# A change to a kernel

A Trainium2 kernel in raw Bass. Each change is traced through the code before it is run; then its result is given, and at the end why.

## The inputs

From the reference program:

~~~python
kernel_name = 'mk_seq_preln_d1_jaxref_r8_2ebc8a'
_drawn_inputs = setup_inputs
def setup_inputs(seed: int=0):
    np.random.seed(seed)
    _w = jnp.asarray
    def _L0_attn_setup():
        import jax, jax.numpy as jnp
        import numpy as np
        HIDDEN = 256
        N_HEADS = 16
        HEAD_DIM = HIDDEN // N_HEADS
        def rotate_half(x):
            x1, x2 = jnp.split(x, 2, axis=-1)
            return jnp.concatenate([-x2, x1], axis=-1)
        key = jax.random.key(seed)
        k0, k1, k2, k3, k4 = jax.random.split(key, 5)
        B, S = (1, 256)
        scale = 1.0 / np.sqrt(HIDDEN)
        return {'hidden_states': jax.random.normal(k0, (B, S, HIDDEN), dtype=jnp.float32), 'Wq': jax.random.normal(k1, (HIDDEN, HIDDEN), dtype=jnp.float32) * scale, 'Wk': jax.random.normal(k2, (HIDDEN, HIDDEN), dtype=jnp.float32) * scale, 'Wv': jax.random.normal(k3, (HIDDEN, HIDDEN), dtype=jnp.float32) * scale, 'Wo': jax.random.normal(k4, (HIDDEN, HIDDEN), dtype=jnp.float32) * scale, 'gate': jnp.zeros((1, N_HEADS, 1, 1), dtype=jnp.float32)}
    _L0_attn_in = _L0_attn_setup()
    def _L0_ffn_setup():
        import jax, jax.numpy as jnp
        import numpy as np
        B, S, D, H = (4, 256, 256, 1024)
        def fwht(x):
            orig_shape = x.shape
            n = orig_shape[-1]
            x = x.reshape(-1, n)
            h = 1
            while h < n:
                xb = x.reshape(-1, n // (2 * h), 2, h)
                a = xb[:, :, 0, :]
                b = xb[:, :, 1, :]
                x = jnp.stack([a + b, a - b], axis=2).reshape(-1, n)
                h *= 2
            scale = jnp.asarray(1.0 / np.sqrt(n), dtype=x.dtype)
            return (x * scale).reshape(orig_shape)
        key = jax.random.key(seed)
        kx, k1, k2, k3 = jax.random.split(key, 4)
        x = jax.random.normal(kx, (B, S, D), dtype=jnp.float32)
        W1 = jax.random.normal(k1, (H, D), dtype=jnp.float32) * (1.0 / np.sqrt(D))
        W2 = jax.random.normal(k2, (D, H), dtype=jnp.float32) * (1.0 / np.sqrt(H))
        W3 = jax.random.normal(k3, (H, D), dtype=jnp.float32) * (1.0 / np.sqrt(D))
        return {'x': x, 'W1': W1, 'W2': W2, 'W3': W3}
    _L0_ffn_in = _L0_ffn_setup()
    _d = {'L0_attn_hidden_states': _L0_attn_in['hidden_states'], 'L0_attn_Wq': _L0_attn_in['Wq'], 'L0_attn_Wk': _L0_attn_in['Wk'], 'L0_attn_Wv': _L0_attn_in['Wv'], 'L0_attn_Wo': _L0_attn_in['Wo'], 'L0_attn_gate': _L0_attn_in['gate'], 'L0_ffn_W1': _L0_ffn_in['W1'], 'L0_ffn_W2': _L0_ffn_in['W2'], 'L0_ffn_W3': _L0_ffn_in['W3']}
    _x0 = _d['L0_attn_hidden_states']
    _d['L0_attn_hidden_states'] = jax.random.normal(jax.random.fold_in(jax.random.key(seed), 1), (4, 256, 256), dtype=_x0.dtype)
    del _x0
    return _d
def setup_inputs(seed=0):
    import zlib
    import numpy as np
    out = dict(_drawn_inputs(seed))
    spreads = {'L0_attn_gate': (0.0, 2.0)}
    factors = {}
    for name, (base, spread) in spreads.items():
        noise = np.random.default_rng([zlib.crc32(name.encode()), seed]).standard_normal(out[name].shape)
        drawn = base * np.exp(spread * noise) if base else spread * noise
        out[name] = jnp.asarray(drawn.astype(out[name].dtype))
    for name, factor in factors.items():
        out[name] = (out[name] * factor).astype(out[name].dtype)
    return out
~~~

## The kernel

This version passes the check below. Parts that the changes do not touch are left out, as marked.

~~~python
from contextlib import ExitStack
import numpy as np
import concourse.bass as bass
from concourse import mybir
F32 = mybir.dt.float32
F32R = mybir.dt.float32r
ALU = mybir.AluOpType
ACT = mybir.ActivationFunctionType
AX = mybir.AxisListType
P = 128
NB, S, D = 4, 256, 256
NH, HD = 16, 16
FF = 1024
TT = S // P
DC = D // P
FC = FF // P
NG = NH // 4
HH = NH // DC
STRIP = 32
VW = HD + 1
MAXROW = 64
EPS = 1e-5
SCALE = HD ** -0.5
C_ID, C_HAD, C_COS, C_SIN, C_MASK = 0, P, 2 * P, 2 * P + S, 2 * P + 2 * S
NCONST = C_MASK + HH
# ... lines 26 to 40 left out
def build(nc, x, wqT, wkT, wvT, woT, gate, w1T, w3T, w2T, const, out):
    with ExitStack() as ctx:
# ... lines 43 to 48 left out
        score_bank = [bank("score_bank0"), bank("score_bank1")]
        exp_bank = [bank("exp_bank0"), bank("exp_bank1")]
        pv_bank = bank("pv_bank")
        misc_bank = [bank("misc_bank0"), bank("misc_bank1")]
        down_bank = bank("down_bank")
        xs = sb("xs", [P, NB, TT, D])
        cst = sb("cst", [P, NCONST])
        ident = cst[:, C_ID:C_ID + P]
        had = cst[:, C_HAD:C_HAD + P]
        cos2 = cst[:, C_COS:C_COS + S].unsqueeze(1).broadcast_to([P, 2, S])
        sin2 = cst[:, C_SIN:C_SIN + S].unsqueeze(1).broadcast_to([P, 2, S])
        mask = cst[:, C_MASK:C_MASK + HH].unsqueeze(2).broadcast_to([P, HH, VW])
        wide_raw = sb("wide_raw", [P, 2, DC, FF])
# ... lines 62 to 67 stand in the diff
        wqkv_lo = sb("wqkv_lo", [P, 3, DC, D], F32R)
        w13_hi = sb("w13_hi", [P, 2, DC, FF], F32R)
        w13_lo = sb("w13_lo", [P, 2, DC, FF], F32R)
        w2_hi = sb("w2_hi", [P, FC, D], F32R)
        w2_lo = sb("w2_lo", [P, FC, D], F32R)
        wo = sb("wo", [P, NG, D])
# ... lines 74 to 79 left out
        hT_hi = sb("hT_hi", [P, DC, S], F32R)
        hT_lo = sb("hT_lo", [P, DC, S], F32R)
        h2T_hi = sb("h2T_hi", [P, DC, S], F32R)
        h2T_lo = sb("h2T_lo", [P, DC, S], F32R)
        prod = sb("prod", [P, 4, 2, S])
# ... lines 85 to 88 left out
        feat = sb("feat", [P, DC, 2, S])
        q_stack = sb("q_stack", [P, NH, S], F32R)
        k_stack = sb("k_stack", [P, NH, S], F32R)
        v_strips = [sb("v_strips0", [P, TT, NH, STRIP]), sb("v_strips1", [P, TT, NH, STRIP])]
        kfT = sb("kfT", [P, TT, D])
        mem = sb("mem", [P, DC, HH, STRIP])
        rowmax = sb("rowmax", [P, TT, NH])
# ... lines 96 to 103 stand in the diff
        inv = sb("inv", [P, 2, STRIP])
        ginv = sb("ginv", [P, 2, STRIP])
        ginv_rows = wide_raw[0:4, 1, :, :]
# ... lines 107 to 118 left out
        (ln_stats, ln_mv, ln_ve, ln_rstd, ln_xn, hT_ps, hT_hi_s, hT_lo_s, h2T_ps, h2T_hi_s, h2T_lo_s) = [
            sem(n) for n in ("ln_stats ln_mv ln_ve ln_rstd ln_xn hT_ps hT_hi_s hT_lo_s h2T_ps h2T_hi_s h2T_lo_s").split()]
# ... lines 121 to 125 left out
        (score_ps, rowmax_s, maxT_ps, nm_hi_s, nm_lo_s, maxrow_in, exp_ps, prob_s, pv_group, att_sb, den_in, den_lin_in,
         inv_s, ginv_s, ginv_row, rden_in, norm_att, norm_lin, comb_s, wo_ps, x2_s) = [sem(n) for n in (
             "score_ps rowmax_s maxT_ps nm_hi_s nm_lo_s maxrow_in exp_ps prob_s pv_group att_sb den_in den_lin_in "
             "inv_s ginv_s ginv_row rden_in norm_att norm_lin comb_s wo_ps x2_s").split()]
# ... lines 130 to 136 stand in the diff
        LN_ORDER.append((1, 0))
        for r in ROUNDS:
# ... lines 139 to 142 left out
        LN = {key: n for n, key in enumerate(LN_ORDER)}
# ... lines 144 to 147 left out
        def _(sp):
            def xv(ap, b):
                return ap[b].rearrange("(t p) d -> p t d", p=P)
# ... lines 151 to 165 left out
            def load_stacks(b, c):
# ... lines 167 to 171 left out
                for m, stack, slots in ((0, q_stack, (0, 1, 0)), (1, k_stack, (0, 0, 1))):
                    for s, half in enumerate(slots):
                        sp.dma_start(stack[HD * s:HD * s + HD, HH * c:HH * c + HH, :].bitcast(F32),
                                     parts[b, half, c, m].rearrange("(h d) n -> d h n", d=HD)).then_inc(stack_in[c], 16)
            def load_max(b):
                for k, (t, ready) in enumerate(((nmT_hi, nm_hi_s), (nmT_lo, nm_lo_s))):
                    sp.wait_ge(ready, b + 1)
                    for tt in range(TT):
                        sp.dma_start(q_stack[MAXROW + k:MAXROW + k + 1, :, tt * P:tt * P + P].bitcast(F32),
# ... lines 181 to 186 stand in the diff
                    if r < 0:
                        load_stacks(0, 0)
                        load_stacks(0, 1)
                if has(r):
                    sp.wait_ge(lin_sb, 2 * (r + 1))
                    if r >= 1:
# ... lines 193 to 198 stand in the diff
                if has(r):
                    sp.wait_ge(att_sb, 2 * (r + 1))
# ... lines 201 to 229 stand in the diff
                act.dma_start(wo[STRIP * j:STRIP * j + HD, :, :],
                              woT.rearrange("(g j e) n -> j e g n", j=4, e=HD)[j]).then_inc(wo_in, 16)
            act.wait_ge(wqkv_in, 48)
            act.activation(wqkv_hi[:], wqkv_raw, ACT.Copy).then_inc(wqkv_hi_s, 1)
# ... lines 234 to 243 left out
            def evac_v(b):
                act.wait_ge(v_ps, b + 1)
                if b < 2:
                    act.wait_ge(v_const, 4)
                else:
                    act.wait_ge(pv_group, NG * (b - 1))
                act.activation(v_strips[b % 2][:, :, :, 0:HD],
                               misc_bank[0][:].rearrange("p t (h e) -> p t h e", e=HD), ACT.Copy).then_inc(v_sb, 1)
            def exp_elu(b):
                act.wait_ge(neg_s, b + 1)
                act.activation(elu, elu, ACT.Exp).then_inc(elu_s, 1)
            def evac_kfT(b):
                act.wait_ge(kfT_ps, b + 1)
# ... lines 257 to 279 stand in the diff
            def evac_att(b, u):
                act.wait_ge(pv_group, NG * b + 2 * u + 2)
                if b >= 1:
                    act.wait_ge(wo_ps, b)
                act.activation(att[:, 2 * u:2 * u + 2, :], pv_bank[:], ACT.Copy).then_inc(att_sb, 1)
            def evac_h2T(b):
                act.wait_ge(h2T_ps, b + 1)
# ... lines 287 to 352 stand in the diff
            pool.memset(wo[:], 0.0).then_inc(wo_zero, 1)
            pool.memset(q_stack[:].bitcast(F32), 0.0).then_inc(stack_zero, 1)
            def ln_power(n):
                if n == 0:
                    pool.wait_ge(mhalf_set, 1)
                pool.wait_ge(ln_ve, n + 1)
                if n >= 1:
                    pool.wait_ge(ln_xn, TT * n)
                pool.tensor_tensor(rstd[:], var_eps[:], mhalf[:], ALU.pow).then_inc(ln_rstd, 1)
            def rope_sums(b):
# ... lines 363 to 365 left out
                    pool.wait_ge(part_lo_s, b)
                pool.wait_ge(rope_prod, 4 * b + 2)
# ... lines 368 to 375 stand in the diff
                pool.tensor_tensor(hid_lo[:, n % 3, :], ffn_work[n % 3], hid_hi[:, n % 3, :].bitcast(F32),
                                   ALU.subtract).then_inc(hid_lo_s, 1)
            def norm_linear(b):
# ... lines 379 to 381 left out
                pool.tensor_tensor(v, v, rden[:, 1, :], ALU.mult).then_inc(norm_lin, 1)
            ln_power(0)
            ln_power(1)
            pool.memset(k_stack[:].bitcast(F32), 0.0).then_inc(k_zero, 1)
            pool.wait_ge(k_zero, 1)
# ... lines 387 to 405 stand in the diff
                dve.memset(v_strips[k][:], 0.0).then_inc(v_const, 1)
            dve.memset(mem[:], 0.0).then_inc(mem_zero, 1)
# ... lines 408 to 410 left out
            def ln_statistics(n):
# ... lines 412 to 440 left out
            def low_h2T(b):
                dve.wait_ge(h2T_hi_s, b + 1)
                dve.tensor_tensor(h2T_lo[:], misc_bank[0][:], h2T_hi[:].bitcast(F32), ALU.subtract).then_inc(h2T_lo_s, 1)
            def row_maxima(b, heads):
                for h in heads:
                    n = NH * b + h
                    dve.wait_ge(score_ps, n + 1)
# ... lines 448 to 462 stand in the diff
                    dve.wait_ge(parts_out, 32 * b)
                dve.tensor_tensor(part_lo[:], roped[:], part_hi[:].bitcast(F32), ALU.subtract).then_inc(part_lo_s, 1)
# ... lines 465 to 485 left out
            def normalise(b):
                dve.wait_ge(rden_in, 32 * (b + 1))
                dve.wait_ge(den_in, 16 * (b + 1))
                v = att[:].rearrange("p g n -> p (g n)")
                dve.tensor_tensor(v, v, rden[:, 0, :], ALU.mult).then_inc(norm_att, 1)
                dve.wait_ge(norm_att, b + 1)
                dve.wait_ge(norm_lin, b + 1)
                dve.tensor_tensor(att[:], att[:], lin, ALU.add).then_inc(comb_s, 1)
            def first_residual(b):
                dve.wait_ge(wo_ps, b + 1)
                dve.tensor_tensor(xs[:, b], xs[:, b], misc_bank[1][:], ALU.add).then_inc(x2_s, 1)
            def low_max(b):
# ... lines 498 to 513 stand in the diff
                if b == 0:
                    dve.wait_ge(gate_s, 3)
                else:
                    dve.wait_ge(ginv_s, 2 * b)
                dve.reciprocal(inv[:], den[:]).then_inc(inv_s, 1)
                dve.wait_ge(inv_s, b + 1)
                if b >= 1:
                    dve.wait_ge(ginv_row, 32 * b)
                for k in range(2):
                    dve.tensor_scalar(ginv[:, k, :], inv[:, k, :], gate2[:, k:k + 1], None, ALU.mult).then_inc(ginv_s, 1)
            def second_residual(b):
# ... lines 525 to 544 stand in the diff
            dve.wait_ge(wqkv_hi_s, 1)
            ln_normalise(0)
            dve.tensor_tensor(wqkv_lo[:], wqkv_raw, wqkv_hi[:].bitcast(F32), ALU.subtract).then_inc(wqkv_lo_s, 1)
# ... lines 548 to 598 stand in the diff
            def claim(bank):
                if bank.name in free:
                    pe.wait_ge(*free[bank.name])
                return bank
            def three(out_ap, lhs, rhs, start, stop, **kw):
                pe.matmul(out_ap, lhs[0], rhs[0], start=start, stop=False, **kw)
                pe.matmul(out_ap, lhs[0], rhs[1], start=False, stop=False, **kw)
                return pe.matmul(out_ap, lhs[1], rhs[0], start=False, stop=stop, **kw)
            def transpose_rows(n):
                which, b = LN_ORDER[n]
                done, reader = ((hT_ps, hT_lo_s), (h2T_ps, h2T_lo_s))[which - 1]
                if n == 0:
                    pe.wait_ge(const_in, 16)
                pe.wait_ge(ln_xn, TT * (n + 1))
                bank = claim(misc_bank[0])
                for c in range(DC):
                    for tt in range(TT):
# ... lines 616 to 644 stand in the diff
                    if h % HH == 0:
                        pe.wait_ge(stack_in[h // HH], 96 * (b + 1))
                    bank = claim(score_bank[h % 2])
                    for tt in range(TT):
                        mm = pe.matmul(bank[:, tt, :], q_stack[0:MAXROW, h, tt * P:tt * P + P], k_stack[0:MAXROW, h, :],
                                       start=True, stop=True)
                    mm.then_inc(score_ps, 1)
# ... lines 652 to 658 stand in the diff
                if h == 0:
                    pe.wait_ge(maxrow_in, 64 * (b + 1))
                bank = claim(exp_bank[h % 2])
                for tt in range(TT):
                    mm = pe.matmul(bank[:, tt, :], k_stack[:, h, tt * P:tt * P + P], q_stack[:, h, :],
                                   start=True, stop=True)
                mm.then_inc(exp_ps, 1)
                free[bank.name] = (prob_s, NH * b + h + 1)
            def product_v(b, g):
# ... lines 668 to 670 left out
                bank = claim(pv_bank) if g % 2 == 0 else pv_bank
                for tt in range(TT):
                    for j in range(4):
                        h = 4 * g + j
                        mm = pe.matmul(bank[STRIP * j:STRIP * j + STRIP, g % 2, :], v_strips[b % 2][:, tt, h, :],
# ... lines 676 to 682 stand in the diff
                    for c in range(DC):
# ... lines 684 to 689 stand in the diff
                for c in range(DC):
                    for tt in range(TT):
                        mm = pe.matmul(bank[:, c, 0:HH * VW], kfT[:, tt, c * P:c * P + P],
                                       v_strips[b % 2][:, tt, HH * c:HH * c + HH, 0:VW],
# ... lines 694 to 736 stand in the diff
                pe.wait_ge(hid_hi_s, n + 1)
                pe.wait_ge(hid_lo_s, n + 1)
                bank = claim(down_bank) if c == 0 else down_bank
                for tt in range(TT):
                    rows = slice(tt * P, tt * P + P)
                    mm = three(bank[:, tt, :], (hid_hi[:, n % 3, rows], hid_lo[:, n % 3, rows]),
                               (w2_hi[:, c, :], w2_lo[:, c, :]), c == 0 and tt == 0, c == FC - 1,
# ... lines 744 to 804 stand in the diff
    from concourse.bass_utils import run_bass_kernel_spmd
    def turned(w):
        return np.ascontiguousarray(np.asarray(w).T)
    gates = np.ascontiguousarray(np.repeat(np.asarray(L0_attn_gate).reshape(NG, 4).T.reshape(NH, 1), P // NH, axis=0))
# ... lines 809 to 821 left out
~~~

## The check

Each version is built for the chip and then run in the instruction-level simulator with its race detector on. The run must end, and the outputs must be finite and agree with the reference within bounds. A version can fail by a data race, a semaphore race, a deadlock, NaN or inf, wrong values, a read of memory that it has not written, or a refusal by the build. The simulator fills memory that was never written with NaN and refuses most reads of bytes that still belong to an earlier tile.

## Change 1, to the kernel above

~~~diff
--- before.py
+++ after.py
@@ -62,6 +62,7 @@
         narrow_raw = sb("narrow_raw", [P, 2048])
         wqkv_raw = narrow_raw[:, 0:3 * DC * D].rearrange("p (m c n) -> p m c n", m=3, c=DC)
         w2_raw = narrow_raw[:, :].rearrange("p (c n) -> p c n", c=FC)
+        w2_b = wide_raw[:, 1, :, :].rearrange("p c (k n) -> p (c k) n", n=D)
         rden = narrow_raw[:, :].rearrange("p (k n) -> p k n", k=2)
         ffn_work = [wide_raw[:, 0, 0, 256 * k:256 * k + 256] for k in range(3)]
         wqkv_hi = sb("wqkv_hi", [P, 3, DC, D], F32R)
@@ -96,8 +97,6 @@
         nmT_hi = sb("nmT_hi", [TT * NH, P], F32R)
         nmT_lo = sb("nmT_lo", [TT * NH, P], F32R)
         prob = sb("prob", [P, 8, TT, S])
-        w2_a = prob[:, 0:4, :, :].rearrange("p a b n -> p (a b) n")
-        w2_b = prob[:, 4:8, :, :].rearrange("p a b n -> p (a b) n")
         att = sb("att", [P, NG, S])
         lin = wide_raw[:, 0, 1, :].rearrange("p (g n) -> p g n", g=NG)
         den = sb("den", [P, 2, STRIP])
@@ -130,7 +129,12 @@
         (up_ps, tanh_s, gated_s, hid_s, hid_hi_s, hid_lo_s, down_ps, y_s, y_out) = [sem(n) for n in (
             "up_ps tanh_s gated_s hid_s hid_hi_s hid_lo_s down_ps y_s y_out").split()]
         block = ctx.enter_context(nc.Block())
-        ROUNDS = range(-1, NB + 1)
+        ROUNDS = range(-1, NB + 2)
+        LAST = FC * NB
+        def chunk(b, c):
+            return FC * b + c if 0 <= b < NB else None
+        def chunk_bank(n):
+            return (exp_bank if n % FC >= 6 else score_bank)[n % 2]
         def has(b):
             return 0 <= b < NB
         LN_ORDER = []
@@ -181,6 +185,9 @@
                                      t[tt * NH:tt * NH + NH, :].bitcast(F32)).then_inc(maxrow_in, 16)
             def den_rows(src, k, signal):
                 sp.dma_start(den[:, k, :], src[HD:P:STRIP].rearrange("p g n -> p (g n)")).then_inc(signal, 16)
+            def store(b):
+                sp.wait_ge(y_s, b + 1)
+                sp.dma_start(xv(out, b), xs[:, b]).then_inc(y_out, 16)
             for r in ROUNDS:
                 if has(r + 1):
                     write_parts(r + 1)
@@ -193,6 +200,8 @@
                         sp.wait_ge(inv_s, r)
                     den_rows(lin, 1, den_lin_in)
                     load_max(r)
+                if has(r - 2):
+                    store(r - 2)
                 if has(r) and has(r + 1):
                     load_stacks(r + 1, 0)
                     load_stacks(r + 1, 1)
@@ -201,29 +210,26 @@
                     den_rows(att, 0, den_in)
                     sp.wait_ge(ginv_s, 2 * (r + 1))
                     if r == 0:
-                        sp.wait_ge(w13_lo_s, 1)
+                        sp.wait_ge(w2_lo_s, 1)
                     else:
                         sp.wait_ge(rden_in, 32 * r)
                     for k in range(2):
                         sp.dma_start(ginv_rows[:, k, :], ginv[:, k, :]).then_inc(ginv_row, 16)
                     sp.wait_ge(ginv_row, 32 * (r + 1))
                     if r == 0:
-                        sp.wait_ge(had_ps, 4)
+                        sp.wait_ge(fly, 6)
                     else:
                         sp.wait_ge(norm_lin, r)
                         sp.wait_ge(norm_att, r)
                     for k in range(2):
                         sp.dma_start(rden[:, k, :],
                                      ginv_rows[:, k, :].unsqueeze(1).broadcast_to([4, STRIP, NG * S])).then_inc(rden_in, 16)
-                if has(r - 1):
-                    sp.wait_ge(y_s, r)
-                    sp.dma_start(xv(out, r - 1), xs[:, r - 1]).then_inc(y_out, 16)
             sp.wait_ge(y_out, 16 * NB)
             sp.wait_ge(parts_out, 32 * NB)
         @block.scalar
         def _(act):
+            act.dma_start(cst[:], const).then_inc(const_in, 16)
             act.dma_start(wqkv_raw[:, 2], wvT.rearrange("(c p) n -> p c n", p=P)).then_inc(wqkv_in, 16)
-            act.dma_start(cst[:], const).then_inc(const_in, 16)
             act.dma_start(gcol[:], gate).then_inc(gate_in, 16)
             act.wait_ge(wo_zero, 1)
             for j in range(4):
@@ -257,23 +263,20 @@
                 if b >= 1:
                     act.wait_ge(mem_ps, b)
                 act.activation(kfT[:], misc_bank[0][:], ACT.Copy).then_inc(kfT_sb, 1)
-            def evac_lin(b):
-                for u in range(2):
-                    act.wait_ge(lin_ps, 2 * b + u + 1)
-                    if b == 0:
-                        act.wait_ge(w13_lo_s, 1)
-                    else:
-                        act.wait_ge(comb_s, b)
-                    act.activation(lin[:, 2 * u:2 * u + 2, :], misc_bank[u][:], ACT.Copy).then_inc(lin_sb, 1)
+            def evac_lin(b, u):
+                act.wait_ge(lin_ps, 2 * b + u + 1)
+                if b == 0:
+                    act.wait_ge(w13_lo_s, 1)
+                else:
+                    act.wait_ge(comb_s, b)
+                act.activation(lin[:, 2 * u:2 * u + 2, :], misc_bank[u][:], ACT.Copy).then_inc(lin_sb, 1)
             def split_max(b):
                 act.wait_ge(maxT_ps, b + 1)
                 if b >= 1:
                     act.wait_ge(maxrow_in, 64 * b)
-                act.activation(nmT_hi[:], misc_bank[1][0:TT * NH, 0, 0:P], ACT.Copy, scale=-1.0).then_inc(nm_hi_s, 1)
+                act.activation(nmT_hi[:], pv_bank[0:TT * NH, 0, 0:P], ACT.Copy, scale=-1.0).then_inc(nm_hi_s, 1)
             def exp_head(b, h):
                 act.wait_ge(exp_ps, NH * b + h + 1)
-                if b == 0 and h == 0:
-                    act.wait_ge(w2_lo_s, 1)
                 if NH * b + h >= 8:
                     act.wait_ge(pv_group, (NH * b + h - 8) // 4 + 1)
                 act.activation(prob[:, h % 8], exp_bank[h % 2][:], ACT.Exp, scale=SCALE).then_inc(prob_s, 1)
@@ -287,66 +290,81 @@
                 if b >= 1:
                     act.wait_ge(up_ps, FC * b)
                 act.activation(h2T_hi[:], misc_bank[0][:], ACT.Copy).then_inc(h2T_hi_s, 1)
-            def ffn_tanh(b, c):
-                n = FC * b + c
+            def ffn_tanh(n):
                 act.wait_ge(up_ps, n + 1)
                 if n == 0:
                     act.wait_ge(w13_lo_s, 1)
                 if n >= 3:
                     act.wait_ge(hid_hi_s, n - 2)
                     act.wait_ge(hid_lo_s, n - 2)
-                act.activation(ffn_work[n % 3], score_bank[c % 2][:, 0, :], ACT.Tanh, scale=0.5).then_inc(tanh_s, 1)
-            def split_hid(b, c):
-                n = FC * b + c
+                act.activation(ffn_work[n % 3], chunk_bank(n)[:, 0, :], ACT.Tanh, scale=0.5).then_inc(tanh_s, 1)
+            def split_hid(n):
                 act.wait_ge(hid_s, n + 1)
                 if n >= 3:
                     act.wait_ge(down_ps, n - 2)
                 act.activation(hid_hi[:, n % 3, :], ffn_work[n % 3], ACT.Copy).then_inc(hid_hi_s, 1)
+            def ffn_step(n):
+                if n is not None:
+                    if n < LAST:
+                        ffn_tanh(n)
+                    if 1 <= n <= LAST:
+                        split_hid(n - 1)
             def split_wide():
                 act.wait_ge(w13_in, 32)
                 act.activation(w13_hi[:], wide_raw[:], ACT.Copy).then_inc(w13_hi_s, 1)
-            def prepare_w2():
+            def gate_exponential():
                 act.wait_ge(gate_in, 16)
                 act.activation(gexp[:], gcol[:], ACT.Exp, scale=-1.0).then_inc(gate_exp, 1)
-                for u, src in enumerate((score_bank[0], score_bank[1], exp_bank[0], exp_bank[1])):
-                    act.wait_ge(had_ps, u + 1)
-                    act.activation(w2_a[:, 2 * u:2 * u + 2, :], src[:], ACT.Copy, scale=1.0 / 64).then_inc(had_sb, 1)
+            def evac_hadamard(u):
+                act.wait_ge(had_ps, u + 1)
+                act.activation(w2_raw[:, 2 * u:2 * u + 2, :], score_bank[u % 2][:], ACT.Copy, scale=1.0 / 64).then_inc(had_sb, 1)
+            def split_w2():
                 act.wait_ge(fly, 6)
                 act.activation(w2_hi[:], w2_b, ACT.Copy).then_inc(w2_hi_s, 1)
             evac_hT(0)
             for r in ROUNDS:
                 if has(r + 1):
+                    evac_v(r + 1)
+                ffn_step(chunk(r - 2, 6))
+                if has(r + 1):
                     split_parts(r + 1)
-                    evac_v(r + 1)
                 if r < 0:
                     split_wide()
-                if has(r):
-                    evac_lin(r)
+                    gate_exponential()
+                if has(r):
+                    evac_lin(r, 0)
+                ffn_step(chunk(r - 2, 7))
+                if has(r):
                     split_max(r)
+                    evac_lin(r, 1)
                 if has(r - 1):
                     evac_h2T(r - 1)
-                    for c in range(4):
-                        ffn_tanh(r - 1, c)
-                        split_hid(r - 1, c)
+                ffn_step(chunk(r - 1, 0))
+                ffn_step(chunk(r - 1, 1))
                 for g in range(NG):
                     if has(r):
-                        for h in range(4 * g, 4 * g + 4):
-                            exp_head(r, h)
-                        if g == 2:
+                        exp_head(r, 4 * g)
+                        exp_head(r, 4 * g + 1)
+                    ffn_step(chunk(r - 1, 2 + g))
+                    if r == 0:
+                        evac_hadamard(g)
+                    if has(r):
+                        exp_head(r, 4 * g + 2)
+                        exp_head(r, 4 * g + 3)
+                    if g == 0 and has(r + 1):
+                        exp_elu(r + 1)
+                    if g == 2:
+                        if has(r):
                             evac_att(r, 0)
-                    if has(r - 1):
-                        ffn_tanh(r - 1, 4 + g)
-                        split_hid(r - 1, 4 + g)
-                    if g == 1 and has(r + 1):
-                        exp_elu(r + 1)
+                        if has(r + 1):
+                            evac_kfT(r + 1)
                 if has(r):
                     evac_att(r, 1)
-                if has(r + 1):
-                    evac_kfT(r + 1)
                 if has(r + 2):
                     evac_hT(r + 2)
-                if r < 0:
-                    prepare_w2()
+                if r == 0:
+                    split_w2()
+            ffn_step(LAST)
         @block.gpsimd
         def _(pool):
             pool.memset(mhalf[:], -0.5).then_inc(mhalf_set, 1)
@@ -368,8 +386,9 @@
                 pool.tensor_tensor(roped[:, 0], prod[:, 0], prod[:, 1], ALU.subtract).then_inc(rope_sum, 1)
                 pool.wait_ge(rope_prod, 4 * b + 4)
                 pool.tensor_tensor(roped[:, 1], prod[:, 2], prod[:, 3], ALU.add).then_inc(rope_sum, 1)
-            def hid_low(b, c):
-                n = FC * b + c
+            def hid_low(n):
+                if n is None or n < 0:
+                    return
                 pool.wait_ge(hid_hi_s, n + 1)
                 if n >= 3:
                     pool.wait_ge(down_ps, n - 2)
@@ -387,19 +406,25 @@
             pool.memset(k_stack[MAXROW:MAXROW + 2].bitcast(F32), 1.0).then_inc(stack_zero, 1)
             pool.wait_ge(stack_zero, 2)
             rope_sums(0)
-            for r in ROUNDS:
-                if has(r + 1) and r >= 0:
+            pool.wait_ge(w13_hi_s, 1)
+            pool.tensor_tensor(w13_lo[:], wide_raw[:], w13_hi[:].bitcast(F32), ALU.subtract).then_inc(w13_lo_s, 1)
+            for r in range(0, NB + 2):
+                hid_low(chunk(r - 2, 5))
+                if has(r + 1):
                     rope_sums(r + 1)
-                if r < 0:
-                    pool.wait_ge(w13_hi_s, 1)
-                    pool.tensor_tensor(w13_lo[:], wide_raw[:], w13_hi[:].bitcast(F32), ALU.subtract).then_inc(w13_lo_s, 1)
                 if has(r - 1):
                     norm_linear(r - 1)
+                if not has(r):
+                    hid_low(chunk(r - 2, 6))
+                if has(r - 1):
                     ln_power(LN[(2, r - 1)])
-                    for c in range(FC):
-                        hid_low(r - 1, c)
-                if has(r + 2) and r >= 0:
-                    ln_power(LN[(1, r + 2)])
+                if has(r):
+                    hid_low(chunk(r - 2, 6))
+                hid_low(chunk(r - 2, 7))
+                for c in range(5):
+                    hid_low(chunk(r - 1, c))
+                    if c == 2 and has(r + 2):
+                        ln_power(LN[(1, r + 2)])
         @block.vector
         def _(dve):
             for k in range(2):
@@ -448,15 +473,15 @@
                     if h == 0 and b >= 1:
                         dve.wait_ge(maxT_ps, b)
                     dve.tensor_reduce(rowmax[:, :, h], score_bank[h % 2][:], AX.X, ALU.max).then_inc(rowmax_s, 1)
-            def rope_products(b):
+            def rope_product(b, k):
                 if b == 0:
                     dve.wait_ge(const_in, 16)
                 else:
                     dve.wait_ge(rope_sum, 2 * b)
                     dve.wait_ge(feat_s, b)
                 dve.wait_ge(qk_ps, 2 * (b + 1))
-                for k, (c, table) in enumerate(((0, cos2), (1, sin2), (1, cos2), (0, sin2))):
-                    dve.tensor_tensor(prod[:, k], misc_bank[c][:], table, ALU.mult).then_inc(rope_prod, 1)
+                c, table = ((0, cos2), (1, sin2), (1, cos2), (0, sin2))[k]
+                dve.tensor_tensor(prod[:, k], misc_bank[c][:], table, ALU.mult).then_inc(rope_prod, 1)
             def low_parts(b):
                 dve.wait_ge(part_hi_s, b + 1)
                 if b >= 1:
@@ -498,16 +523,17 @@
                 dve.wait_ge(nm_hi_s, b + 1)
                 if b >= 1:
                     dve.wait_ge(maxrow_in, 64 * b)
-                dve.scalar_tensor_tensor(out=nmT_lo[:], in0=misc_bank[1][0:TT * NH, 0, 0:P], scalar=-1.0,
+                dve.scalar_tensor_tensor(out=nmT_lo[:], in0=pv_bank[0:TT * NH, 0, 0:P], scalar=-1.0,
                                          in1=nmT_hi[:].bitcast(F32), op0=ALU.mult, op1=ALU.subtract).then_inc(nm_lo_s, 1)
-            def ffn_gate(b, c):
-                n = FC * b + c
+            def ffn_gate(n):
+                if n is None:
+                    return
                 work = ffn_work[n % 3]
                 dve.wait_ge(tanh_s, n + 1)
-                dve.scalar_tensor_tensor(out=work, in0=work, scalar=1.0, in1=score_bank[c % 2][:, 0, :],
+                dve.scalar_tensor_tensor(out=work, in0=work, scalar=1.0, in1=chunk_bank(n)[:, 0, :],
                                          op0=ALU.add, op1=ALU.mult).then_inc(gated_s, 1)
                 dve.wait_ge(gated_s, n + 1)
-                dve.tensor_tensor(work, work, score_bank[c % 2][:, 1, :], ALU.mult).then_inc(hid_s, 1)
+                dve.tensor_tensor(work, work, chunk_bank(n)[:, 1, :], ALU.mult).then_inc(hid_s, 1)
             def reciprocals(b):
                 dve.wait_ge(den_in, 16 * (b + 1))
                 dve.wait_ge(den_lin_in, 16 * (b + 1))
@@ -525,20 +551,22 @@
                 dve.wait_ge(down_ps, FC * (b + 1))
                 dve.wait_ge(ln_xn, TT * (LN[(2, b)] + 1))
                 dve.tensor_tensor(xs[:, b], xs[:, b], down_bank[:], ALU.add).then_inc(y_s, 1)
-            def prepare_weights():
+            def gate_weights():
                 dve.wait_ge(gate_exp, 1)
                 dve.tensor_scalar(gsum[:], gexp[:], 1.0, None, ALU.add).then_inc(gate_s, 1)
                 dve.wait_ge(gate_s, 1)
                 dve.reciprocal(gate2[:, 1:2], gsum[:]).then_inc(gate_s, 1)
                 dve.wait_ge(gate_s, 2)
                 dve.tensor_scalar(gate2[:, 0:1], gate2[:, 1:2], -1.0, 1.0, ALU.mult, ALU.add).then_inc(gate_s, 1)
+            def butterflies():
                 dve.wait_ge(had_sb, 4)
-                for s, (src, dst) in enumerate(((w2_a, w2_b), (w2_b, w2_a), (w2_a, w2_b))):
+                for s, (src, dst) in enumerate(((w2_raw, w2_b), (w2_b, w2_raw), (w2_raw, w2_b))):
                     if s >= 1:
                         dve.wait_ge(fly, 2 * s)
                     i, o = (v.rearrange("p (o k i) n -> p o k (i n)", k=2, i=4 >> s) for v in (src, dst))
                     for k, op in enumerate((ALU.add, ALU.subtract)):
                         dve.tensor_tensor(o[:, :, k], i[:, :, 0], i[:, :, 1], op).then_inc(fly, 1)
+            def low_w2():
                 dve.wait_ge(w2_hi_s, 1)
                 dve.tensor_tensor(w2_lo[:], w2_b, w2_hi[:].bitcast(F32), ALU.subtract).then_inc(w2_lo_s, 1)
             ln_statistics(0)
@@ -548,51 +576,54 @@
             low_hT(0)
             ln_statistics(1)
             for r in ROUNDS:
-                if has(r):
-                    row_maxima(r, range(0, 4))
-                if has(r + 1):
-                    rope_products(r + 1)
-                if has(r):
-                    row_maxima(r, range(4, 8))
-                if has(r + 1):
-                    low_parts(r + 1)
-                if has(r - 1):
-                    normalise(r - 1)
-                if has(r):
-                    row_maxima(r, range(8, 12))
+                for h in range(NH):
+                    if has(r):
+                        row_maxima(r, (h,))
+                    if h == 1 and has(r - 1):
+                        reciprocals(r - 1)
+                    if 5 <= h < 9 and has(r + 1):
+                        rope_product(r + 1, h - 5)
+                    if h == 9:
+                        ffn_gate(chunk(r - 2, 6))
+                    if h == 11 and has(r - 1):
+                        normalise(r - 1)
+                    if h == 12 and has(r + 1):
+                        low_parts(r + 1)
+                if not has(r):
+                    ffn_gate(chunk(r - 2, 7))
                 if has(r - 1):
                     first_residual(r - 1)
                     ln_statistics(LN[(2, r - 1)])
                 if has(r):
-                    row_maxima(r, range(12, 16))
+                    ffn_gate(chunk(r - 2, 7))
                 if has(r - 1):
                     ln_normalise(LN[(2, r - 1)])
-                    low_h2T(r - 1)
                 if has(r):
                     low_max(r)
                 if has(r - 1):
-                    for c in range(4):
-                        ffn_gate(r - 1, c)
+                    low_h2T(r - 1)
+                ffn_gate(chunk(r - 1, 0))
+                ffn_gate(chunk(r - 1, 1))
+                if has(r - 2):
+                    second_residual(r - 2)
                 for g in range(NG):
                     if g == 0 and has(r + 1):
                         negative_part(r + 1)
-                    if has(r - 1):
-                        ffn_gate(r - 1, 4 + g)
-                    if g == 2 and has(r + 1):
+                    ffn_gate(chunk(r - 1, 2 + g))
+                    if g == 0 and has(r + 2) and r >= 0:
+                        ln_statistics(LN[(1, r + 2)])
+                    if g == 1 and has(r + 1):
                         features(r + 1)
-                if has(r + 2) and r >= 0:
-                    ln_statistics(LN[(1, r + 2)])
-                if has(r - 1):
-                    second_residual(r - 1)
+                if r == 0:
+                    gate_weights()
+                    butterflies()
                 if has(r + 1):
                     memory_strips(r + 1)
                 if has(r + 2):
                     ln_normalise(LN[(1, r + 2)])
                     low_hT(r + 2)
-                if r < 0:
-                    prepare_weights()
-                if has(r):
-                    reciprocals(r)
+                if r == 0:
+                    low_w2()
         @block.tensor
         def _(pe):
             free = {}
@@ -616,29 +647,30 @@
                         mm = pe.transpose(bank[:, c, tt * P:tt * P + P], xn[:, tt, c * P:c * P + P], ident)
                 mm.then_inc(done, 1)
                 free[bank.name] = (reader, b + 1)
-            def project_qk(b):
-                if b == 0:
-                    pe.wait_ge(wqkv_hi_s, 1)
-                    pe.wait_ge(wqkv_lo_s, 1)
-                pe.wait_ge(hT_hi_s, b + 1)
-                pe.wait_ge(hT_lo_s, b + 1)
-                for c in range(DC):
-                    bank = claim(misc_bank[c])
-                    for m in range(2):
-                        for k in range(DC):
-                            cols = slice(c * P, c * P + P)
-                            mm = three(bank[:, m, :], (wqkv_hi[:, m, k, cols], wqkv_lo[:, m, k, cols]),
-                                       (hT_hi[:, k, :], hT_lo[:, k, :]), k == 0, k == DC - 1)
+            def project_qk(b, part):
+                if part == 0:
+                    if b == 0:
+                        pe.wait_ge(wqkv_hi_s, 1)
+                        pe.wait_ge(wqkv_lo_s, 1)
+                    pe.wait_ge(hT_hi_s, b + 1)
+                    pe.wait_ge(hT_lo_s, b + 1)
+                c, m = divmod(part, 2)
+                bank = claim(misc_bank[c]) if m == 0 else misc_bank[c]
+                cols = slice(c * P, c * P + P)
+                for k in range(DC):
+                    mm = three(bank[:, m, :], (wqkv_hi[:, m, k, cols], wqkv_lo[:, m, k, cols]),
+                               (hT_hi[:, k, :], hT_lo[:, k, :]), k == 0, k == DC - 1)
+                if m == 1:
                     mm.then_inc(qk_ps, 1)
-                    free[bank.name] = (rope_prod, 4 * (b + 1))
-            def project_v(b):
-                bank = claim(misc_bank[0])
-                for tt in range(TT):
-                    rows = slice(tt * P, tt * P + P)
-                    for k in range(DC):
-                        mm = three(bank[:, tt, :], (hT_hi[:, k, rows], hT_lo[:, k, rows]),
-                                   (wqkv_hi[:, 2, k, :], wqkv_lo[:, 2, k, :]), k == 0, k == DC - 1)
-                mm.then_inc(v_ps, 1)
+                free[bank.name] = (rope_prod, 4 * (b + 1))
+            def project_v(b, tt):
+                bank = claim(misc_bank[0]) if tt == 0 else misc_bank[0]
+                rows = slice(tt * P, tt * P + P)
+                for k in range(DC):
+                    mm = three(bank[:, tt, :], (hT_hi[:, k, rows], hT_lo[:, k, rows]),
+                               (wqkv_hi[:, 2, k, :], wqkv_lo[:, 2, k, :]), k == 0, k == DC - 1)
+                if tt == TT - 1:
+                    mm.then_inc(v_ps, 1)
                 free[bank.name] = (v_sb, b + 1)
             def scores(b, heads):
                 for h in heads:
@@ -652,7 +684,7 @@
                     free[bank.name] = (rowmax_s, NH * b + h + 1)
             def transpose_max(b):
                 pe.wait_ge(rowmax_s, NH * (b + 1))
-                bank = claim(misc_bank[1])
+                bank = claim(pv_bank)
                 pe.transpose(bank[0:TT * NH, 0, 0:P], rowmax[:].rearrange("p t h -> p (t h)"), ident).then_inc(maxT_ps, 1)
                 free[bank.name] = (nm_lo_s, b + 1)
             def shifted_scores(b, h):
@@ -676,7 +708,7 @@
                                        prob[:, h % 8, tt, :], start=(tt == 0), stop=(tt == TT - 1))
                 mm.then_inc(pv_group, 1)
                 free[bank.name] = (att_sb, 2 * b + g // 2 + 1)
-            def memory(b):
+            def transpose_features(b):
                 pe.wait_ge(feat_s, b + 1)
                 bank = claim(misc_bank[0])
                 for tt in range(TT):
@@ -684,6 +716,7 @@
                         mm = pe.transpose(bank[:, tt, c * P:c * P + P], feat[:, c, 1, tt * P:tt * P + P], ident)
                 mm.then_inc(kfT_ps, 1)
                 free[bank.name] = (kfT_sb, b + 1)
+            def memory(b):
                 pe.wait_ge(kfT_sb, b + 1)
                 pe.wait_ge(v_sb, b + 1)
                 bank = claim(misc_bank[1])
@@ -694,43 +727,49 @@
                                        start=(tt == 0), stop=(tt == TT - 1))
                 mm.then_inc(mem_ps, 1)
                 free[bank.name] = (mem_sb, 2 * (b + 1))
-            def read_memory(b):
+            def read_memory(b, c):
                 pe.wait_ge(mem_sb, 2 * (b + 1))
-                for c in range(DC):
-                    bank = claim(misc_bank[c])
-                    for u in range(2):
-                        mm = pe.matmul(bank[:, u, :], mem[:, c, 4 * u:4 * u + 4, :].rearrange("p h e -> p (h e)"),
-                                       feat[:, c, 0, :], start=True, stop=True)
-                    mm.then_inc(lin_ps, 1)
-                    free[bank.name] = (lin_sb, 2 * b + c + 1)
-            def project_out(b):
-                if b == 0:
-                    pe.wait_ge(wo_in, 64)
-                pe.wait_ge(comb_s, b + 1)
-                bank = claim(misc_bank[1])
-                for tt in range(TT):
-                    for g in range(NG):
-                        mm = pe.matmul(bank[:, tt, :], att[:, g, tt * P:tt * P + P], wo[:, g, :],
-                                       start=(g == 0), stop=(g == NG - 1))
-                mm.then_inc(wo_ps, 1)
+                bank = claim(misc_bank[c])
+                for u in range(2):
+                    mm = pe.matmul(bank[:, u, :], mem[:, c, 4 * u:4 * u + 4, :].rearrange("p h e -> p (h e)"),
+                                   feat[:, c, 0, :], start=True, stop=True)
+                mm.then_inc(lin_ps, 1)
+                free[bank.name] = (lin_sb, 2 * b + c + 1)
+            def project_out(b, part):
+                tt, half = divmod(part, 2)
+                if part == 0:
+                    if b == 0:
+                        pe.wait_ge(wo_in, 64)
+                    pe.wait_ge(comb_s, b + 1)
+                bank = claim(misc_bank[1]) if part == 0 else misc_bank[1]
+                for g in (2 * half, 2 * half + 1):
+                    mm = pe.matmul(bank[:, tt, :], att[:, g, tt * P:tt * P + P], wo[:, g, :],
+                                   start=(g == 0), stop=(g == NG - 1))
+                if part == 3:
+                    mm.then_inc(wo_ps, 1)
                 free[bank.name] = (x2_s, b + 1)
-            def ffn_up(b, c):
-                if c == 0:
+            def ffn_up(n, m):
+                if n is None or n >= LAST:
+                    return
+                b, c = divmod(n, FC)
+                if m == 0 and c == 0:
                     if b == 0:
                         pe.wait_ge(w13_hi_s, 1)
                         pe.wait_ge(w13_lo_s, 1)
                     pe.wait_ge(h2T_hi_s, b + 1)
                     pe.wait_ge(h2T_lo_s, b + 1)
-                bank = claim(score_bank[c % 2])
+                bank = claim(chunk_bank(n)) if m == 0 else chunk_bank(n)
                 cols = slice(c * P, c * P + P)
-                for m in range(2):
-                    for k in range(DC):
-                        mm = three(bank[:, m, :], (w13_hi[:, m, k, cols], w13_lo[:, m, k, cols]),
-                                   (h2T_hi[:, k, :], h2T_lo[:, k, :]), k == 0, k == DC - 1)
-                mm.then_inc(up_ps, 1)
-                free[bank.name] = (hid_s, FC * b + c + 1)
-            def ffn_down(b, c):
-                n = FC * b + c
+                for k in range(DC):
+                    mm = three(bank[:, m, :], (w13_hi[:, m, k, cols], w13_lo[:, m, k, cols]),
+                               (h2T_hi[:, k, :], h2T_lo[:, k, :]), k == 0, k == DC - 1)
+                if m == 1:
+                    mm.then_inc(up_ps, 1)
+                free[bank.name] = (hid_s, n + 1)
+            def ffn_down(n):
+                if n < 0:
+                    return
+                b, c = divmod(n, FC)
                 if n == 0:
                     pe.wait_ge(w2_hi_s, 1)
                     pe.wait_ge(w2_lo_s, 1)
@@ -744,61 +783,77 @@
                                skip_group_check=True)
                 mm.then_inc(down_ps, 1)
                 free[bank.name] = (y_s, b + 1)
-            def ffn(b, c):
-                if c < FC:
-                    ffn_up(b, c)
-                if c >= 2:
-                    ffn_down(b, c - 2)
-            def hadamard():
-                pe.wait_ge(w2_in, 16)
-                for u, bank in enumerate((score_bank[0], score_bank[1], exp_bank[0], exp_bank[1])):
-                    for k in range(2):
-                        mm = pe.matmul(bank[:, k, :], had, w2_raw[:, 2 * u + k, :], start=True, stop=True)
-                    mm.then_inc(had_ps, 1)
-                    free[bank.name] = (had_sb, u + 1)
+            def ffn_step(n):
+                if n is not None:
+                    ffn_up(n, 0)
+                    ffn_up(n, 1)
+                    ffn_down(n - 2)
+            def hadamard(u):
+                if u == 0:
+                    pe.wait_ge(w2_in, 16)
+                bank = claim(score_bank[u % 2])
+                for k in range(2):
+                    mm = pe.matmul(bank[:, k, :], had, w2_raw[:, 2 * u + k, :], start=True, stop=True)
+                mm.then_inc(had_ps, 1)
+                free[bank.name] = (had_sb, u + 1)
             transpose_rows(0)
             for r in ROUNDS:
-                if has(r):
-                    scores(r, range(0, 4))
-                if has(r + 1):
-                    project_qk(r + 1)
-                if has(r):
-                    scores(r, range(4, 8))
-                if has(r + 1):
-                    project_v(r + 1)
-                if has(r):
-                    scores(r, range(8, 12))
-                if has(r - 1):
-                    project_out(r - 1)
-                if has(r):
-                    read_memory(r)
-                    scores(r, range(12, 16))
+                early = chunk(r - 2, 6)
+                for h in range(NH):
+                    if has(r):
+                        scores(r, (h,))
+                    if h < 4 and has(r + 1):
+                        project_qk(r + 1, h)
+                    if h in (4, 5) and has(r + 1):
+                        project_v(r + 1, h - 4)
+                    if h == 6:
+                        ffn_up(early, 0)
+                    if h == 7:
+                        ffn_up(early, 1)
+                    if h == 8 and early is not None:
+                        ffn_down(early - 2)
+                    if h == 11 and not has(r):
+                        ffn_step(chunk(r - 2, 7))
+                    if h >= 12 and has(r - 1):
+                        project_out(r - 1, h - 12)
+                if has(r):
+                    read_memory(r, 0)
+                    ffn_step(chunk(r - 2, 7))
+                    transpose_max(r)
+                    read_memory(r, 1)
                 if has(r - 1):
                     transpose_rows(LN[(2, r - 1)])
-                if has(r):
-                    transpose_max(r)
-                if has(r - 1):
-                    for c in range(4):
-                        ffn(r - 1, c)
+                ffn_step(chunk(r - 1, 0))
+                ffn_step(chunk(r - 1, 1))
                 for g in range(NG):
+                    n = chunk(r - 1, 2 + g)
                     if has(r):
-                        for h in range(4 * g, 4 * g + 4):
-                            shifted_scores(r, h)
+                        shifted_scores(r, 4 * g)
+                    ffn_up(n, 0)
+                    if has(r):
+                        shifted_scores(r, 4 * g + 1)
+                    ffn_up(n, 1)
+                    if r == 0:
+                        hadamard(g)
+                    if has(r):
+                        shifted_scores(r, 4 * g + 2)
+                    if n is not None:
+                        ffn_down(n - 2)
+                    if has(r):
+                        shifted_scores(r, 4 * g + 3)
                         if g >= 1:
                             product_v(r, g - 1)
-                    if has(r - 1):
-                        ffn(r - 1, 4 + g)
+                    if has(r + 1):
+                        if g == 2:
+                            transpose_features(r + 1)
+                        if g == 3:
+                            memory(r + 1)
                 if has(r):
                     product_v(r, NG - 1)
-                if has(r - 1):
-                    ffn(r - 1, FC)
-                    ffn(r - 1, FC + 1)
-                if has(r + 1):
-                    memory(r + 1)
                 if has(r + 2):
                     transpose_rows(LN[(1, r + 2)])
-                if r < 0:
-                    hadamard()
+            ffn_step(LAST)
+            ffn_step(LAST + 1)
 def kernel(L0_attn_hidden_states, L0_attn_Wq, L0_attn_Wk, L0_attn_Wv, L0_attn_Wo, L0_attn_gate,
            L0_ffn_W1, L0_ffn_W2, L0_ffn_W3):
     import concourse.bacc as bacc
~~~

### Trace

1. Hunks in order.
- `w2_b` moves onto `wide_raw[:, 1]`; `w2_a` and the `prob` aliases go.
- `ROUNDS` runs -1..5; `chunk`, `chunk_bank`: FFN chunks 6 and 7 use `exp_bank`, the others `score_bank`.
- SP: `store(r - 2)` after `load_max`; round-0 waits become `w2_lo_s` and `fly >= 6`.
- ACT: DMA order swapped; `evac_lin` split; `split_max` reads `pv_bank`; `exp_head` loses its `w2_lo_s` wait; `evac_hadamard` writes `w2_raw` in place; loop reordered.
- Pool: `hid_low(n)`; `w13_lo` before the loop; new order.
- DVE: `rope_product`, `low_max` on `pv_bank`, butterflies on `w2_raw`/`w2_b` in round 0, `reciprocals(r - 1)` at h == 1.
- PE: projections cut into parts, `transpose_max` into `pv_bank`, `hadamard(u)` on `score_bank[u % 2]`, new loop.

2. Does round -1 close `misc_bank[0]`? PE issues `project_qk(0, 0..3)`, then `project_v(0, 0)` claims `(rope_prod, 4)`. DVE runs `rope_product(0, 0..3)` on `qk_ps >= 2`. ACT runs `evac_v(0)` before `split_parts(0)`; `v_ps` needs only DVE's products. `transpose_features(0)` claims `(v_sb, 1)`, and `memory(0)` waits `kfT_sb`, given by ACT at g == 2. No cycle among the printed lines.

3. `w2_b` over `wide_raw[:, 1]`, 8 x 256 per partition, the shape of `w2_raw`. The first butterfly overwrites raw W3 data read by ACT (`w13_hi`) and Pool (`w13_lo`). Chain: `evac_lin(0, 0)` has `act.wait_ge(w13_lo_s, 1)`, ACT later runs `evac_hadamard`, DVE waits `had_sb >= 4`. Pool's subtract itself waited `w13_hi_s`. Ordered. `ginv_rows` shares these bytes: SP waits `w2_lo_s >= 1`, and `low_w2` waited `w2_hi_s`, so both readers of `w2_b` are done.

4. In-place Hadamard. `hadamard(u)` reads `w2_raw` chunks 2u, 2u+1; `evac_hadamard(u)` overwrites those two after `had_ps >= u + 1`. Later matmuls read other chunks. Banks: u = 0, 1 claim `(rowmax_s, 15)`, `(rowmax_s, 16)`; u = 2, 3 claim `(had_sb, 1)`, `(had_sb, 2)`; `scores(1, 0)` claims `(had_sb, 3)`. Butterflies wait `fly >= 2`, `fly >= 4`, covering both halves of the previous stage. `rden` overwrites `narrow_raw` after `fly >= 6`, the last read. The load of `w2_raw` is left out.

5. Can `w2_lo_s` deadlock? DVE's `low_w2` ends round 0; ACT's `split_w2` ends round 0 after `evac_hT(2)`, whose transpose needs `ln_normalise` of (1, 2), issued by DVE before `low_w2`. SP's `ginv_s >= 2` now comes from DVE round 1, h == 1. DVE reaches it after `row_maxima(1, 0..1)`, which need `stack_in[0] >= 192`; `load_stacks(1, *)` is issued earlier in SP round 0. `den_rows(att)` precedes too. `write_parts(2)` follows in SP round 1. `normalise(0)` at h == 11 needs `rden_in >= 32`, all inside SP round 0. Live.

6. `transpose_max` in `pv_bank`. Round 0: nothing in `free`. Round r >= 1: claims `(att_sb, 2r)`, from `evac_att(r - 1, 1)`. Readers are ACT `split_max`, then DVE `low_max` behind `nm_hi_s`, so never together. `product_v(r, 0)` claims `(nm_lo_s, r + 1)`. The Trainium skill, "PSUM — Partial Sum Buffer", says a `first_mm` matmul clears the bits over its bank and quadrants; `start=(tt == 0)` covers each strip, so the transposed maxima are overwritten.

7. Do split groups keep their accumulation? `project_out` parts 0, 1 finish tt = 0 before part 2 starts tt = 1; only `scores`, on other banks, lie between. `ffn_up(n, 0)` and `(n, 1)` are separate closed groups. Claims at part 2 of `project_qk` and part 0 of `project_out` are present; in rounds 1 and 2 the latter waits `(rope_prod, 4(r + 2))`, produced at DVE h = 5..8.

8. `exp_bank` for chunks 6, 7. Round 2, n = 6: `ffn_up(6, 0)` claims `exp_bank[0]` at `(prob_s, 31)`; chunk 7 claims `(prob_s, 32)`. `shifted_scores(2, 0)` claims `(hid_s, 7)`, head 1 `(hid_s, 8)`. ACT's tanh reads on `up_ps`, DVE on `tanh_s`. Round 5: chunk 30 claims `(hid_s, 23)`? No: round 3's `shifted_scores` reset it to `(prob_s, 63)`, chunk 22 took it in round 4, leaving `(hid_s, 23)` for chunk 30. Met in round 4. `scores(r, 0)` claims `(hid_s, chunk(r - 2, 4) + 1)`, gated in the previous round.

9. Liveness, round 2. PE h == 8: `ffn_down(4)` needs `hid_hi_s >= 5` (ACT round 1, `ffn_step(5)`) and `hid_lo(4)` (Pool round 1). Pool round 2 opens with `hid_low(5)`, needing `split_hid(5)` in ACT `ffn_step(6)`, after `evac_v(3)` and `up_ps >= 7` (PE h = 5, 7). `rope_sums(3)` follows, then `split_parts(3)`, `low_parts(3)` at DVE h == 12. `norm_linear(1)` feeds `normalise(1)` at h == 11; `project_out` at h == 12 waits `comb_s >= 2`. `ffn_gate(6)` at h == 9 needs `tanh_s >= 7`: given. No cycle.

10. Second half of round 2. PE: `read_memory(2, 0)` claims `(v_sb, 4)`; `ffn_step(7)` runs `ffn_down(5)`; `read_memory(2, 1)` claims `(x2_s, 2)`. `transpose_rows` claims `(lin_sb, 5)`. DVE's `ln_statistics` precedes `ffn_gate(7)`; Pool's `ln_power` precedes `hid_low(6)`. ACT `ffn_step(7)`: tanh(7) needs `hid_lo_s >= 5`, `split_hid(6)` needs `hid_s >= 7`. `ffn_step(8)` runs `ffn_down(6)`; `ffn_step(9)` runs `ffn_down(7)`, needing `split_hid(7)` in ACT `ffn_step(8)` and Pool `hid_low(7)`. `ffn_down(8)` claims `(y_s, 1)`; `second_residual(0)` waits `down_ps >= 8` just after `ffn_gate(9)`. Consistent.

11. Tail. Round 4: PE runs `ffn_step(23)` at h == 11, DVE gates 22, normalises, gates 23, then `first_residual(3)`; Pool `hid_low(21)`, `norm_linear(3)`, `hid_low(22)`. Round 5: `ffn_down(28)`, `ffn_down(29)`; after the loop `ffn_down(30)`, `(31)`. ACT's `ffn_step(LAST)` gives `split_hid(31)`; Pool round 5 gives 29, 30, 31. `y_s = 4`, `store(3)`, `y_out = 64`. Each chunk is handled once.

12. `store(r - 2)` ahead of `load_stacks(r + 1)`. `y_s >= 1` needs PE `ffn_step(9)`, before `shifted_scores(2, 0)`; `load_max(2)` is already issued. Not blocking.

13. Write-after-read on moved items. `lin`: `evac_lin(b)` waits `comb_s >= b`, downstream of `den_lin_in` through `reciprocals`. `den[:, 0]` in round r: SP passed `inv_s >= r` earlier. `read_memory(r)` reads `feat` and `mem` of r before `features(r + 1)` at DVE g == 1; DVE has by then passed `low_h2T` (r >= 1), behind a transpose issued after both reads. In round 0 `low_max(0)` covers only `read_memory(0, 0)`; cover for `read_memory(0, 1)` rests on the bodies of `negative_part` and `features`, which are left out. The `LN_ORDER` loop is also left out; the printed order alternates (2, r - 1), (1, r + 2) on all three engines, with `ln_power((1, r + 2))` after `hid_low(chunk 2)`, needing ACT g == 1, before DVE's `ln_normalise`. `ln_statistics` at g == 0 follows DVE's `ln_normalise((2, r - 1))`.

14. Neighbours on ACT. `evac_hadamard`, `gate_exponential` and `split_w2` use buffers of their own. Tanh on `ffn_work[n % 3]` keeps `hid_hi_s` and `hid_lo_s >= n - 2`. The removed `w2_lo_s` wait guarded only the `prob` alias, now gone. `gate_weights` in round 0 precedes `reciprocals(0)`, which waits `gate_s >= 3`.

15. No printed line gives a fault. The riskiest new access is the butterfly write into `wide_raw[:, 1]`, closed by `act.wait_ge(w13_lo_s, 1)` through `had_sb >= 4`. A residual risk is a race on `feat` in round 0, decided in lines left out. The forecast is a pass.

Verdict before the run: it passes the check (chance of passing: 62 in 100).

### Result

The version deadlocked.

~~~text
DeadlockException: Deadlock detected!
simulate(): machine quiescent with 43 timeline(s) still parked — deadlock:
  core 0 I-1018: parked on SemWait { wait: SyncWait { sync_type: semaphore, id: 157, ant_name: Some("score_ps"), wait_mode: sem_ge_imm, wait_value: Some(6), wait_reg: None }, receive_overhead_ns: 7 }
  core 0 I-1673: parked on SemWait { wait: SyncWait { sync_type: semaphore, id: 141, ant_name: Some("rope_prod"), wait_mode: sem_ge_imm, wait_value: Some(8), wait_reg: None }, receive_overhead_ns: 29 }
~~~

## Trying a fix

The first parked wait is DVE in round 0: `row_maxima(0, (5,))` needs `score_ps` >= 16 * 0 + 5 + 1 = 6. The second is PE's claim in `project_v(1, 0)`: `project_qk(1, ...)` left `misc_bank[0]` at `(rope_prod, 4 * (1 + 1))`, hence 8. Round -1 gave only 4 products. PE stands at h == 4 and has not issued `scores(0, (5,))`. DVE issues the products at h 5 to 8, each after that head's maxima, so the eighth needs `score_ps` >= 9. The added line `if h in (4, 5) and has(r + 1):` closes the cycle, also in rounds 1 and 2. The claim must follow head 8's scores. Moving the two PE parts to h 8 and 9 supplies this and leaves the DVE schedule alone.

~~~diff
--- before.py
+++ after.py
@@ -805,6 +805,6 @@
                     if h < 4 and has(r + 1):
                         project_qk(r + 1, h)
-                    if h in (4, 5) and has(r + 1):
-                        project_v(r + 1, h - 4)
+                    if h in (8, 9) and has(r + 1):
+                        project_v(r + 1, h - 8)
                     if h == 6:
                         ffn_up(early, 0)
~~~

PE now has head 8's scores issued before it waits for the fourth product, so DVE can reach h == 8. `v_ps` comes after head 9's scores, before anything needs DVE's `ffn_gate(chunk(r - 2, 6))` at h == 9, so `evac_v` and the tanh can run. No count or buffer changes. The remaining risk is a fault the early stop hid, above all a race on `feat` or `mem` in round 0, or a wait in left-out lines. Chance of passing: 70 in 100.

The patched version passed the check.

The run confirms that the patch cures the deadlock, and no race on `feat` or `mem` came up; the patched version was not run on a chip. With DVE's products at h 5 to 8, h == 8 is the earliest slot for the claim. The second part of `project_v` makes no claim and could share that slot; h == 9 only keeps the spacing of one part per head. Given up is `project_v` beside heads 4 and 5. "The claim must follow head 8's scores" holds for that DVE schedule; issuing `rope_product` earlier is another place to mend.

## Why change 1 failed

The rule comes from the code: a `wait_ge` holds back everything its engine issues after it, so a claim may not wait for work that itself needs a later instruction of the same engine. In the earlier passing kernel all four products followed `row_maxima(r, range(0, 4))`, whose scores PE had issued before `project_qk`.

A chip would hang too: the Trainium skill, "Debugging Trainium Hangs", names unsatisfiable semaphore waits as a cause.

The trace in hindsight. Step 2 tested the claim of `project_v` only in round -1: "`project_v(0, 0)` claims `(rope_prod, 4)`". There `has(r)` is false, so no `scores` or `row_maxima` interleave. No step repeated it for round 0. Step 7 noted that the products are "produced at DVE h = 5..8" but set this only against `project_out` at h == 12. Setting it against `if h in (4, 5)` and `dve.wait_ge(score_ps, n + 1)` shows the cycle, all in printed lines.

Step 9's "No cycle" is false: it assumed that PE passes h == 4, which would block in rounds 0 to 2 alike. Step 5's "Live" assumed that round 0 ends. Step 15's "No printed line gives a fault" is false.

The "No" in step 8 is a slip: chunk 30 does claim `(hid_s, 23)`, as that step then concludes. Step 14's "buffers of their own" is wrong: `w2_raw` and `w2_b` alias `narrow_raw` and `wide_raw`. The possible `feat` race of step 13 concerns lines that the patched version keeps, and its run reported no race.

To carry over. When two engines' work is interleaved by a shared loop index, write each claim's semaphore value beside the index at which the other engine produces it, and what that engine waits for first. Do this in the first round where all branches that touch the claim are active, not only in the prologue.
